# A change to a kernel

A Trainium2 kernel in Tile for eight cores. Each change is traced through the code before it is run; then its result is given, and at the end why.

## The inputs

From the reference program:

~~~python
kernel_name = 'mk_decoder_postln_d1_seqx_r4_7a6b06'
~~~

The reference program's inputs, by name, type and shape, before any split over the cores:

~~~text
x: bfloat16 [16, 256, 512]
ctx_2048: bfloat16 [16, 256, 512]
L0_attn_Wq: bfloat16 [512, 512]
L0_attn_Wk: bfloat16 [512, 512]
L0_attn_Wv: bfloat16 [512, 512]
L0_attn_Wo: bfloat16 [512, 512]
L0_attn_lambda_q1: bfloat16 [16]
L0_attn_lambda_k1: bfloat16 [16]
L0_attn_lambda_q2: bfloat16 [16]
L0_attn_lambda_k2: bfloat16 [16]
L0_attn_subln_weight: bfloat16 [32]
L0_xattn_Wq: bfloat16 [256, 256]
L0_xattn_bq: bfloat16 [256]
L0_xattn_Wk: bfloat16 [256, 256]
L0_xattn_bk: bfloat16 [256]
L0_xattn_Wv: bfloat16 [256, 256]
L0_xattn_bv: bfloat16 [256]
L0_xattn_Wo: bfloat16 [256, 256]
L0_xattn_bo: bfloat16 [256]
L0_ffn_W_up: bfloat16 [2048, 512]
L0_ffn_W_gate: bfloat16 [2048, 512]
L0_ffn_W_down: bfloat16 [512, 2048]
~~~

## The kernel

This version passes the check below.

~~~python
import math
import concourse.bass as bass
from concourse import mybir
from concourse.masks import make_identity
AF = mybir.ActivationFunctionType
ALU = mybir.AluOpType
AX = mybir.AxisListType
F32 = mybir.dt.float32
BF = mybir.dt.bfloat16
I32 = mybir.dt.int32
C8 = ("core_a", "core_b", "hbm")
GROUPS = [list(range(8))]
LAMBDA_INIT = 0.8 - 0.6 * math.exp(-0.3 * 12)
def input_shard_spec():
    return {
        "x": (C8, None, None),
        "ctx_2048": (C8, None, None),
        "L0_ffn_W_up": (C8, None),
        "L0_ffn_W_gate": (C8, None),
        "L0_ffn_W_down": (None, C8),
    }
class Kernel:
    def __init__(self, tc, ins, outs, const, work, pt_pool, sc, pv, mm):
        self.tc, self.nc, self.ins, self.outs = tc, tc.nc, ins, outs
        self.const, self.work, self.pt_pool = const, work, pt_pool
        self.sc, self.pv, self.mm = sc, pv, mm
    def load_t(self, name, ap, rows, cols):
        t = self.const.tile([128, cols // 128, rows], BF, name=name)
        self.nc.sync.dma_start_transpose(out=t[:], in_=ap)
        return t
    def setup(self):
        nc, c, ins = self.nc, self.const, self.ins
        self.xT = [None, None]
        self.xT[0] = self.load_t("xT0", ins["x"][0], 256, 512)
        self.wqT = c.tile([128, 4, 512], BF, name="wqT")
        self.wkT = c.tile([128, 4, 512], BF, name="wkT")
        for lo, hi in ((0, 128), (128, 512)):
            nc.sync.dma_start_transpose(out=self.wqT[:, :, lo:hi], in_=ins["L0_attn_Wq"][lo:hi, :])
            nc.sync.dma_start_transpose(out=self.wkT[:, :, lo:hi], in_=ins["L0_attn_Wk"][lo:hi, :])
            if lo == 0:
                self.wvT = self.load_t("wvT", ins["L0_attn_Wv"][:, :], 512, 512)
        self.xT[1] = self.load_t("xT1", ins["x"][1], 256, 512)
        lam = c.tile([16, 4], BF, name="lam")
        for i, n in enumerate(("q1", "k1", "q2", "k2")):
            nc.gpsimd.dma_start(out=lam[:, i:i + 1], in_=ins["L0_attn_lambda_" + n].rearrange("(p o) -> p o", o=1))
        self.bqk = c.tile([128, 2, 2], BF, name="bqk")
        for i, n in enumerate(("bq", "bk")):
            nc.gpsimd.dma_start(out=self.bqk[:, i, :], in_=ins["L0_xattn_" + n].rearrange("(j p) -> p j", p=128))
        self.bvb = c.tile([128, 256], BF, name="bvb")
        nc.gpsimd.dma_start(out=self.bvb[:], in_=ins["L0_xattn_bv"].rearrange("(o f) -> o f", o=1).partition_broadcast(128))
        subw = c.tile([128, 1], BF, name="subw")
        for q in range(4):
            nc.gpsimd.dma_start(out=subw[32 * q:32 * q + 32, :], in_=ins["L0_attn_subln_weight"].rearrange("(p o) -> p o", o=1))
        self.bo = c.tile([128, 256], BF, name="bo")
        nc.gpsimd.memset(self.bo[:], 0.0)
        nc.gpsimd.dma_start(out=self.bo[0:1, :], in_=ins["L0_xattn_bo"].rearrange("(o f) -> o f", o=1))
        self.ones0 = c.tile([128, 512], BF, name="ones0")
        nc.gpsimd.memset(self.ones0[:], 0.0)
        nc.gpsimd.memset(self.ones0[0:1, :], 1.0)
        self.xn, self.cx = [], []
        for b in range(2):
            self.xn.append(c.tile([128, 2, 512], BF, name=f"xn{b}"))
            self.cx.append(c.tile([128, 2, 512], BF, name=f"cx{b}"))
        self.mask = c.tile([128, 2], F32, name="mask")
        nc.vector.memset(self.mask[:, 0:1], 0.0)
        nc.vector.memset(self.mask[:, 1:2], 1.0)
        for q in range(4):
            nc.vector.memset(self.mask[32 * q:32 * q + 16, 0:1], 1.0)
            nc.vector.memset(self.mask[32 * q:32 * q + 16, 1:2], 0.0)
        self.ident = c.tile([128, 128], BF, name="ident")
        make_identity(nc, self.ident[:])
        self.ones = c.tile([128, 128], F32, name="ones")
        nc.gpsimd.memset(self.ones[:], 1.0)
        self.mhalf = c.tile([128, 2], F32, name="mhalf")
        nc.gpsimd.memset(self.mhalf[:], -0.5)
        self.vA = [c.tile([128, 2, 16, 33], BF, name=f"vA{b}") for b in range(2)]
        self.vX = [c.tile([128, 4, 16, 17], BF, name=f"vX{b}") for b in range(2)]
        for b in range(2):
            nc.gpsimd.memset(self.vA[b][:, :, :, 32:33], 1.0)
            nc.gpsimd.memset(self.vX[b][:, :, :, 16:17], 1.0)
        lp = c.tile([16, 2], F32, name="lp")
        lv = lam[:].rearrange("p (a b) -> p a b", b=2)
        nc.vector.tensor_tensor(lp[:], lv[:, :, 0], lv[:, :, 1], ALU.mult)
        ps = self.mm.tile([128, 512], F32, name="mm")
        nc.tensor.matmul(ps[:, 0:2], self.ones[0:16, :], lp[:], start=True, stop=True)
        le = c.tile([128, 2], F32, name="le")
        nc.scalar.activation(le[:], ps[:, 0:2], AF.Exp)
        self.neglam = c.tile([128, 1], F32, name="neglam")
        nc.vector.scalar_tensor_tensor(self.neglam[:], le[:, 1:2], -LAMBDA_INIT, le[:, 0:1], ALU.add, ALU.subtract)
        self.subw = c.tile([128, 1], F32, name="subwf")
        nc.vector.tensor_scalar(self.subw[:], subw[:], 1.0 - LAMBDA_INIT, None, ALU.mult)
        self.bqkf = c.tile([128, 2, 2], F32, name="bqkf")
        nc.vector.tensor_copy(self.bqkf[:], self.bqk[:])
    def setup_late(self):
        ins = self.ins
        nc, c = self.nc, self.const
        self.woT = self.load_t("woT", ins["L0_attn_Wo"][:, :], 512, 512)
        nc.gpsimd.tensor_scalar(self.woT[:], self.woT[:], self.subw[:, 0:1], None, ALU.mult)
        self.xwqT = self.load_t("xwqT", ins["L0_xattn_Wq"][:, :], 256, 256)
        self.xwkT = self.load_t("xwkT", ins["L0_xattn_Wk"][:, :], 256, 256)
        self.xwvT = self.load_t("xwvT", ins["L0_xattn_Wv"][:, :], 256, 256)
        self.xwoT = self.load_t("xwoT", ins["L0_xattn_Wo"][:, :], 256, 256)
        for t, n, b in ((self.xn, "x", 0), (self.cx, "ctx_2048", 0), (self.xn, "x", 1), (self.cx, "ctx_2048", 1)):
            nc.sync.dma_start(out=t[b][:], in_=ins[n][b].rearrange("(a p) e -> p a e", p=128))
        self.raw = c.tile([128, 3, 1024], BF, name="raw")
        for i, (n, rows, cols) in enumerate((("up", 256, 512), ("gate", 256, 512), ("down", 512, 256))):
            nc.sync.dma_start_transpose(
                out=self.raw[:, i, :].rearrange("p (k r) -> p k r", r=rows), in_=ins["L0_ffn_W_" + n][:, :])
    def ffn_weights(self):
        tc, nc, c = self.tc, self.nc, self.const
        junk = c.tile([128, 1024], BF, name="junk")
        part = c.tile([128, 3], F32, name="part")
        for i in range(3):
            nc.vector.scalar_tensor_tensor(junk[:], self.raw[:, i, :], -1.0, self.raw[:, i, :], ALU.mult, ALU.max, accum_out=part[:, i:i + 1])
        ps = self.mm.tile([128, 512], F32, name="mm")
        nc.tensor.matmul(ps[:, 0:3], self.ones[:], part[:], start=True, stop=True)
        mine = c.tile([128, 8], F32, name="mine")
        nc.vector.memset(mine[:], 0.0)
        nc.vector.tensor_copy(mine[:, 0:3], ps[:, 0:3])
        every = c.tile([128, 8, 8], F32, name="every")
        with tc.collective(replica_groups=GROUPS, shared_outs=[every[:]], sems=1) as cc:
            n = cc.remote_dma_broadcast_einops(every[:], mine[:], remote_sem=cc.sems[0], repeat="R p f -> S p R f")
            cc.wait_inc(cc.sems[0], n, acquire=[every[:]])
        tot = c.tile([128, 8], F32, name="tot")
        nc.vector.tensor_reduce(tot[:], every[:].rearrange("p r f -> p f r"), AX.X, ALU.add)
        s = c.tile([128, 3], F32, name="s")
        nc.vector.tensor_scalar(s[:], tot[:, 0:3], 1.0 / (2048 * 512), 1e-8, ALU.mult, ALU.add)
        thr = c.tile([128, 2, 3], F32, name="thr")
        nc.vector.tensor_scalar(thr[:, 0, :], s[:], 0.5, None, ALU.mult)
        nc.vector.tensor_scalar(thr[:, 1, :], s[:], -0.5, None, ALU.mult)
        self.hsu = thr[:, 0, 0:1]
        cs = c.tile([128, 1], F32, name="cs")
        nc.vector.tensor_tensor(cs[:], thr[:, 0, 0:1], s[:, 1:2], ALU.mult)
        self.cs = c.tile([128, 1], F32, name="cs2")
        nc.vector.tensor_tensor(self.cs[:], cs[:], s[:, 2:3], ALU.mult)
        yield 200
        q = self.raw
        for i in range(3):
            nc.vector.tensor_scalar(junk[:], q[:, i, :], thr[:, 0, i:i + 1], None, ALU.is_gt)
            nc.vector.tensor_scalar(q[:, i, :], q[:, i, :], thr[:, 1, i:i + 1], None, ALU.is_lt)
            nc.vector.tensor_tensor(q[:, i, :], junk[:], q[:, i, :], ALU.subtract)
        self.wg = c.tile([128, 8, 3, 1024], BF, name="wg")
        with tc.collective(replica_groups=GROUPS, shared_outs=[self.wg[:]], sems=1) as cc:
            n = cc.remote_dma_broadcast_einops(self.wg[:], q[:], remote_sem=cc.sems[0], repeat="R p a f -> S p R a f")
            cc.wait_inc(cc.sems[0], n, acquire=[self.wg[:]])
        yield 100
    def rsqrt(self, v, n):
        nc, w = self.nc, self.work
        y = w.tile([128, n], F32, name=f"rs_y{n}")
        t = w.tile([128, n], F32, name=f"rs_t{n}")
        if n <= 2:
            nc.gpsimd.tensor_tensor(y[:], v, self.mhalf[:, 0:n], ALU.pow)
            return y
        nc.vector.tensor_scalar(t[:].bitcast(I32), v.bitcast(I32), 1, None, ALU.logical_shift_right)
        nc.vector.tensor_scalar(y[:].bitcast(I32), t[:].bitcast(I32), -1.0, float(0x5F3759DF), ALU.mult, ALU.add)
        for _ in range(3):
            nc.vector.tensor_tensor(t[:], y[:], y[:], ALU.mult)
            nc.vector.scalar_tensor_tensor(t[:], t[:], -0.5, v, ALU.mult, ALU.mult)
            nc.vector.scalar_tensor_tensor(y[:], t[:], 1.5, y[:], ALU.add, ALU.mult)
        return y
    def layernorm(self, ps, out):
        nc, w = self.nc, self.work
        st = w.tile([128, 6], F32, name="ln_st")
        mv = w.tile([128, 2], F32, name="ln_mv")
        ve = w.tile([128, 1], F32, name="ln_ve")
        nc.vector.bn_stats(st[:], ps)
        nc.vector.bn_aggr(mv[:], st[:])
        nc.vector.tensor_scalar(ve[:], mv[:, 1:2], 1e-5, None, ALU.add)
        r = self.rsqrt(ve[:], 1)
        nc.vector.tensor_scalar(out, ps, mv[:, 0:1], r[:, 0:1], ALU.subtract, ALU.mult)
    def a_proj_qk(self, b, j):
        nc, c = self.nc, self.const
        xT = self.xT[b]
        for which, wT in (("q", self.wqT), ("k", self.wkT)):
            ps = self.mm.tile([128, 512], F32, name="mm")
            for k in range(4):
                nc.tensor.matmul(ps[:, 0:256], wT[:, k, j * 128:j * 128 + 128], xT[:, k, :], start=k == 0, stop=k == 3)
            if which == "q":
                t = c.tile([128, 2, 256], BF, name=f"qA{b}{j}")
                for s in range(2):
                    nc.vector.tensor_scalar(t[:, s, :], ps[:, 0:256], self.mask[:, s:s + 1], None, ALU.mult)
                self.qA[b, j] = t
            else:
                t = c.tile([128, 256], BF, name=f"kA{b}{j}")
                nc.vector.tensor_copy(t[:], ps[:, 0:256])
                self.kA[b, j] = t
            yield 440
    def a_proj_v(self, b):
        nc = self.nc
        for st in range(2):
            ps = self.mm.tile([128, 512], F32, name="mm")
            for k in range(4):
                nc.tensor.matmul(ps[:], self.xT[b][:, k, st * 128:st * 128 + 128], self.wvT[:, k, :], start=k == 0, stop=k == 3)
            nc.vector.tensor_copy(self.vA[b][:, st, :, 0:32], ps[:].rearrange("p (h e) -> p h e", e=32))
            yield 860
    def a_steps(self, b):
        nc, w = self.nc, self.work
        at = self.const.tile([128, 2, 16, 32], BF, name=f"at{b}")
        self.at[b] = at
        def pv_work(j, qp, pT):
            o = self.pv.tile([128, 2, 2, 2, 33], F32, name="pv")
            for tt in range(2):
                for hh in range(2):
                    h = 4 * j + 2 * qp + hh
                    for s in range(2):
                        for st in range(2):
                            nc.tensor.matmul(o[:, tt, hh, s, :], pT[:, st, hh, s, tt * 128:tt * 128 + 128],
                                             self.vA[b][:, st, h, :], start=st == 0, stop=st == 1)
                if tt == 0:
                    yield
            h0 = 4 * j + 2 * qp
            r = w.tile([128, 2, 2, 2], F32, name="a_r")
            nc.vector.reciprocal(r[:], o[:, :, :, :, 32])
            a2 = w.tile([128, 2, 2, 32], F32, name="a_2")
            a1 = w.tile([128, 2, 2, 32], F32, name="a_1")
            rr = [r[:, :, :, s:s + 1].broadcast_to([128, 2, 2, 32]) for s in range(2)]
            nc.vector.scalar_tensor_tensor(a2[:], o[:, :, :, 1, 0:32], self.neglam[:, 0:1], rr[1], ALU.mult, ALU.mult)
            nc.vector.tensor_tensor(a1[:], o[:, :, :, 0, 0:32], rr[0], ALU.mult)
            nc.vector.tensor_tensor(at[:, :, h0:h0 + 2, :], a1[:], a2[:], ALU.add)
            yield
        for j in range(4):
            for qp in range(2):
                q, kk = self.qA[b, j], self.kA[b, j]
                pT = self.pt_pool.tile([128, 2, 2, 2, 256], BF, name="pT")
                for st in range(2):
                    sc = self.sc.tile([128, 2, 512], F32, name="sc")
                    for hh in range(2):
                        r = 32 * (2 * qp + hh)
                        nc.tensor.matmul(sc[:, hh, :], kk[r:r + 32, st * 128:st * 128 + 128],
                                         q[r:r + 32].rearrange("p s t -> p (s t)"), start=True, stop=True, tile_position=(r, 0))
                    nc.scalar.activation(pT[:, st].rearrange("p h s t -> p (h s t)"), sc[:].rearrange("p h t -> p (h t)"), AF.Exp, scale=0.25)
                    yield
                self.pv_queue.append(pv_work(j, qp, pT))
    def a_post(self, b):
        nc, w = self.nc, self.work
        at = self.at[b]
        an = w.tile([128, 2, 512], BF, name="an")
        for tt in range(2):
            sq = w.tile([128, 16, 32], BF, name="sq")
            nc.vector.tensor_tensor(sq[:], at[:, tt], at[:, tt], ALU.mult)
            ms = w.tile([128, 16], F32, name="ms")
            nc.vector.tensor_reduce(ms[:], sq[:], AX.X, ALU.add)
            nc.vector.tensor_scalar(ms[:], ms[:], 1.0 / 32, 1e-5, ALU.mult, ALU.add)
            r = self.rsqrt(ms[:], 16)
            nc.vector.tensor_tensor(an[:, tt].rearrange("p (h e) -> p h e", e=32), at[:, tt], r[:].unsqueeze(2).broadcast_to([128, 16, 32]), ALU.mult)
            yield 0
        yield 0
        yield 0
        pt = self.mm.tile([128, 4, 256], BF, name="mm")
        for tt in range(2):
            for k in range(4):
                nc.tensor.transpose(pt[:, k, tt * 128:tt * 128 + 128], an[:, tt, k * 128:k * 128 + 128], self.ident[:])
        aT = w.tile([128, 4, 256], BF, name="tT")
        nc.vector.tensor_copy(aT[:], pt[:])
        yield 560
        x1 = self.const.tile([128, 2, 512], BF, name=f"x1{b}")
        self.x1[b] = x1
        for tt in range(2):
            ps = self.mm.tile([128, 512], F32, name="mm")
            for k in range(4):
                nc.tensor.matmul(ps[:], aT[:, k, tt * 128:tt * 128 + 128], self.woT[:, k, :], start=k == 0, stop=False)
            nc.tensor.matmul(ps[:], self.ident[:], self.xn[b][:, tt, :], start=False, stop=True)
            self.layernorm(ps[:], x1[:, tt, :])
            yield 1100
    def x_kv(self, b):
        nc, c = self.nc, self.const
        cx = self.cx[b]
        for j in range(2):
            ps = self.mm.tile([128, 512], F32, name="mm")
            for k in range(2):
                nc.tensor.matmul(ps[:], self.xwkT[:, k, j * 128:j * 128 + 128], cx[:, k, :], start=k == 0, stop=k == 1)
            t = c.tile([128, 512], BF, name=f"kX{b}{j}")
            nc.vector.tensor_scalar(t[:], ps[:], self.bqkf[:, 1, j:j + 1], None, ALU.add)
            self.kX[b, j] = t
            yield 430
        for st in range(4):
            ps = self.mm.tile([128, 512], F32, name="mm")
            for k in range(2):
                nc.tensor.matmul(ps[:, 0:256], cx[:, k, st * 128:st * 128 + 128], self.xwvT[:, k, :], start=k == 0, stop=k == 1)
            nc.vector.tensor_tensor(self.vX[b][:, st, :, 0:16], ps[:, 0:256].rearrange("p (h e) -> p h e", e=16),
                                    self.bvb[:].rearrange("p (h e) -> p h e", e=16), ALU.add)
            yield 220
    def x_q(self, b):
        nc = self.nc
        for j in range(2):
            ps = self.mm.tile([128, 512], F32, name="mm")
            for k in range(2):
                nc.tensor.matmul(ps[:], self.xwqT[:, k, j * 128:j * 128 + 128], self.x1[b][:, k, :], start=k == 0, stop=k == 1)
            t = self.const.tile([128, 2, 512], BF, name=f"qX{b}{j}")
            for s in range(2):
                nc.vector.tensor_scalar(t[:, s, :], ps[:], self.bqkf[:, 0, j:j + 1], self.mask[:, s:s + 1], ALU.add, ALU.mult)
            self.qX[b, j] = t
            yield 430
    def x_steps(self, b):
        nc, w = self.nc, self.work
        on = self.const.tile([128, 4, 2, 4, 2, 16], BF, name=f"at{b}")
        self.on[b] = on
        state = {}
        def pv_work(j, par, qp, pT):
            if qp == 0:
                state["o"] = self.pv.tile([128, 4, 4, 17], F32, name="pv")
            o = state["o"]
            for hh in range(2):
                qd = 2 * qp + hh
                h = 8 * j + 2 * qd + par
                for tt in range(4):
                    for st in range(4):
                        nc.tensor.matmul(o[:, tt, qd, :], pT[:, st, hh, tt * 128:tt * 128 + 128], self.vX[b][:, st, h, :],
                                         start=st == 0, stop=st == 3)
                    if tt % 2 == 1 and (hh, tt) != (1, 3):
                        yield
            if qp == 1:
                r = w.tile([128, 4, 4], F32, name="x_r")
                nc.vector.reciprocal(r[:], o[:, :, :, 16])
                nc.vector.tensor_tensor(on[:, :, j, :, par, :], o[:, :, :, 0:16], r[:].unsqueeze(3).broadcast_to([128, 4, 4, 16]), ALU.mult)
            yield
        for j in range(2):
            for par in range(2):
                for qp in range(2):
                    kk, q = self.kX[b, j], self.qX[b, j]
                    pT = self.pt_pool.tile([128, 4, 2, 512], BF, name="pT")
                    for st in range(4):
                        sc = self.sc.tile([128, 2, 512], F32, name="sc")
                        for hh in range(2):
                            r = 32 * (2 * qp + hh)
                            nc.tensor.matmul(sc[:, hh, :], kk[r:r + 32, st * 128:st * 128 + 128], q[r:r + 32, par, :],
                                             start=True, stop=True, tile_position=(r, 0))
                        nc.scalar.activation(pT[:, st].rearrange("p h t -> p (h t)"), sc[:].rearrange("p h t -> p (h t)"), AF.Exp, scale=0.25)
                        yield
                    self.pv_queue.append(pv_work(j, par, qp, pT))
    def x_post(self, b):
        nc, w = self.nc, self.work
        on, x1 = self.on[b], self.x1[b]
        pt = self.mm.tile([128, 2, 512], BF, name="mm")
        onf = on[:].rearrange("p t j q a e -> p t (j q a e)")
        for tt in range(4):
            for j in range(2):
                nc.tensor.transpose(pt[:, j, tt * 128:tt * 128 + 128], onf[:, tt, j * 128:j * 128 + 128], self.ident[:])
        oT = w.tile([128, 2, 512], BF, name="tT")
        nc.vector.tensor_copy(oT[:], pt[:])
        yield 560
        x2 = self.const.tile([128, 2, 512], BF, name=f"x2{b}")
        self.x2[b] = x2
        for ot in range(2):
            ps = self.mm.tile([128, 512], F32, name="mm")
            for k in range(2):
                nc.tensor.matmul(ps[:], self.xwoT[:, k, ot * 128:ot * 128 + 128], oT[:, k, :], start=k == 0, stop=False)
            nc.tensor.matmul(ps[:], self.bo[:, ot * 128:ot * 128 + 128], self.ones0[:], start=False, stop=False)
            nc.tensor.matmul(ps[:], self.ident[:], x1[:, ot, :], start=False, stop=True)
            self.layernorm(ps[:], x2[:, ot, :])
            yield 860
        yield 0
        yield 0
        x2T = w.tile([128, 4, 256], BF, name="tT")
        pt = self.mm.tile([128, 4, 256], BF, name="mm")
        for tt in range(2):
            for k in range(4):
                nc.tensor.transpose(pt[:, k, tt * 128:tt * 128 + 128], x2[:, tt, k * 128:k * 128 + 128], self.ident[:])
        nc.vector.tensor_copy(x2T[:], pt[:])
        self.x2T[b] = x2T
        yield 560
    def ffn(self, b, last):
        nc, w = self.nc, self.work
        x2, x2T = self.x2[b], self.x2T[b]
        hT = self.const.tile([128, 16, 256], BF, name="hT")
        for R in range(8):
            if last:
                pair = self.sc.tile([128, 2, 512], F32, name="sc")
                pu, pg = pair[:, 0, :], pair[:, 1, :]
            else:
                pu_t = self.mm.tile([128, 512], F32, name="mm")
                pg_t = self.mm.tile([128, 512], F32, name="mm")
                pu, pg = pu_t[:], pg_t[:]
            for i, p in ((0, pu), (1, pg)):
                wv = self.wg[:, R, i, :].rearrange("p (k r) -> p k r", r=256)
                for half in range(2):
                    for k in range(4):
                        nc.tensor.matmul(p[:, half * 256:half * 256 + 256], wv[:, k, half * 128:half * 128 + 128], x2T[:, k, :],
                                         start=k == 0, stop=k == 3)
                    yield 440
                if i == 0:
                    th = w.tile([128, 512], F32, name="th")
                    nc.scalar.activation(th[:], pu, AF.Tanh, scale=self.hsu)
                    a = w.tile([128, 512], F32, name="silu")
                    nc.vector.scalar_tensor_tensor(a[:], th[:], 1.0, pu, ALU.add, ALU.mult)
                else:
                    nc.vector.scalar_tensor_tensor(hT[:, 2 * R:2 * R + 2, :].rearrange("p a t -> p (a t)"), pg, self.cs[:, 0:1], a[:], ALU.mult, ALU.mult)
        for tt in range(2):
            ps = self.mm.tile([128, 512], F32, name="mm")
            for et in range(16):
                wd = self.wg[:, et // 2, 2, :].rearrange("p (a d) -> p a d", a=2)
                nc.tensor.matmul(ps[:], hT[:, et, tt * 128:tt * 128 + 128], wd[:, et % 2, :], start=et == 0, stop=False)
                if et % 2 == 1:
                    yield 430
            nc.tensor.matmul(ps[:], self.ident[:], x2[:, tt, :], start=False, stop=True)
            y = w.tile([128, 512], BF, name="y")
            self.layernorm(ps[:], y[:])
            self.send(b, tt, y)
            yield 220
    def run(self):
        self.qA, self.kA, self.at, self.x1, self.kX, self.qX, self.on, self.x2, self.x2T = ({} for _ in range(9))
        self.pv_queue = []
        def drain(g):
            for _ in g:
                pass
        def after(slot, *gens):
            return (slot, gens)
        drain(self.a_proj_qk(0, 0))
        drain(self.a_proj_v(0))
        plan = [
            after(0, self.a_proj_qk(0, 1), self.a_proj_qk(0, 2), self.a_proj_qk(0, 3)),
            after(6, self.a_proj_qk(1, 0), self.a_proj_v(1), self.a_proj_qk(1, 1), self.a_proj_qk(1, 2), self.a_proj_qk(1, 3)),
            after(14, self.x_kv(0)),
            after(19, lambda: self.a_post(0), lambda: self.x_q(0)),
            after(28, self.ffn_weights()),
            after(34, self.x_kv(1)),
            after(38, lambda: self.a_post(1), lambda: self.x_q(1)),
            after(69, lambda: self.x_post(0), lambda: self.ffn(0, False)),
        ]
        todo = []
        for slot, gens in plan:
            todo += [(slot, g) for g in gens]
        budget = 0
        slot = 0
        for steps in (self.a_steps(0), self.a_steps(1), self.x_steps(0), self.x_steps(1)):
            for _ in steps:
                while self.pv_queue:
                    if next(self.pv_queue[0], "end") == "end":
                        self.pv_queue.pop(0)
                        continue
                    break
                budget = min(budget + 450, 900)
                while budget > 0 and todo and todo[0][0] <= slot:
                    g = todo[0][1]
                    if callable(g):
                        g = g()
                        todo[0] = (todo[0][0], g)
                    cost = next(g, None)
                    if cost is None:
                        todo.pop(0)
                    else:
                        budget -= max(cost, 100)
                slot += 1
        for g in self.pv_queue:
            drain(g)
        for _, g in todo:
            drain(g() if callable(g) else g)
        drain(self.x_post(1))
        drain(self.ffn(1, True))
    def send(self, b, tt, y):
        tc, nc = self.tc, self.nc
        yg = self.work.tile([128, 8, 512], BF, name="yg")
        with tc.collective(replica_groups=GROUPS, shared_outs=[yg[:]], sems=1) as cc:
            n = cc.remote_dma_broadcast_einops(yg[:], y[:], remote_sem=cc.sems[0], repeat="R p f -> S p R f")
            cc.wait_inc(cc.sems[0], n, acquire=[yg[:]])
        out = self.outs[0].rearrange("(r b) (a p) e -> b a p r e", b=2, p=128)
        nc.sync.dma_start(out=out[b, tt], in_=yg[:])
def kernel(tc, ins, outs):
    nc = tc.nc
    P = bass.MemoryType.PSUM
    with (
        nc.allow_non_contiguous_dma("small parameter vectors"),
        tc.tile_pool(name="const", bufs=1) as const,
        tc.tile_pool(name="work", bufs=2) as work,
        tc.tile_pool(name="pt", bufs=3) as pt_pool,
        tc.tile_pool(name="sc", bufs=2, space=P) as sc,
        tc.tile_pool(name="pv", bufs=2, space=P) as pv,
        tc.tile_pool(name="mm", bufs=2, space=P) as mm,
    ):
        k = Kernel(tc, ins, outs, const, work, pt_pool, sc, pv, mm)
        k.setup()
        k.setup_late()
        k.run()
~~~

## The check

Each version is built for the chip and then run in the instruction-level simulator with its race detector on. The run must end, and the outputs must be finite and agree with the reference within bounds. A version can fail by a data race, a semaphore race, a deadlock, NaN or inf, wrong values, a read of memory that it has not written, or a refusal by the build. The simulator fills memory that was never written with NaN and refuses most reads of bytes that still belong to an earlier tile. Tile gives a tile its slot at its first write; tiles of one tag take their slots in the order in which the code first writes them, while other ready work may be reordered; a deadlock over slots is found when the kernel is built.

## Change 1, to the kernel above

~~~diff
--- before.py
+++ after.py
@@ -31,6 +31,9 @@
     def setup(self):
         nc, c, ins = self.nc, self.const, self.ins
         self.xT = [None, None]
+        lam = c.tile([16, 4], BF, name="lam")
+        for i, n in enumerate(("q1", "k1", "q2", "k2")):
+            nc.scalar.dma_start(out=lam[:, i:i + 1], in_=ins["L0_attn_lambda_" + n].rearrange("(p o) -> p o", o=1))
         self.xT[0] = self.load_t("xT0", ins["x"][0], 256, 512)
         self.wqT = c.tile([128, 4, 512], BF, name="wqT")
         self.wkT = c.tile([128, 4, 512], BF, name="wkT")
@@ -40,9 +43,6 @@
             if lo == 0:
                 self.wvT = self.load_t("wvT", ins["L0_attn_Wv"][:, :], 512, 512)
         self.xT[1] = self.load_t("xT1", ins["x"][1], 256, 512)
-        lam = c.tile([16, 4], BF, name="lam")
-        for i, n in enumerate(("q1", "k1", "q2", "k2")):
-            nc.gpsimd.dma_start(out=lam[:, i:i + 1], in_=ins["L0_attn_lambda_" + n].rearrange("(p o) -> p o", o=1))
         self.bqk = c.tile([128, 2, 2], BF, name="bqk")
         for i, n in enumerate(("bq", "bk")):
             nc.gpsimd.dma_start(out=self.bqk[:, i, :], in_=ins["L0_xattn_" + n].rearrange("(j p) -> p j", p=128))
@@ -112,6 +112,7 @@
         part = c.tile([128, 3], F32, name="part")
         for i in range(3):
             nc.vector.scalar_tensor_tensor(junk[:], self.raw[:, i, :], -1.0, self.raw[:, i, :], ALU.mult, ALU.max, accum_out=part[:, i:i + 1])
+            yield 0, 2
         ps = self.mm.tile([128, 512], F32, name="mm")
         nc.tensor.matmul(ps[:, 0:3], self.ones[:], part[:], start=True, stop=True)
         mine = c.tile([128, 8], F32, name="mine")
@@ -133,17 +134,18 @@
         nc.vector.tensor_tensor(cs[:], thr[:, 0, 0:1], s[:, 1:2], ALU.mult)
         self.cs = c.tile([128, 1], F32, name="cs2")
         nc.vector.tensor_tensor(self.cs[:], cs[:], s[:, 2:3], ALU.mult)
-        yield 200
+        yield 100, 4
         q = self.raw
         for i in range(3):
             nc.vector.tensor_scalar(junk[:], q[:, i, :], thr[:, 0, i:i + 1], None, ALU.is_gt)
             nc.vector.tensor_scalar(q[:, i, :], q[:, i, :], thr[:, 1, i:i + 1], None, ALU.is_lt)
             nc.vector.tensor_tensor(q[:, i, :], junk[:], q[:, i, :], ALU.subtract)
+            yield 0, 2
         self.wg = c.tile([128, 8, 3, 1024], BF, name="wg")
         with tc.collective(replica_groups=GROUPS, shared_outs=[self.wg[:]], sems=1) as cc:
             n = cc.remote_dma_broadcast_einops(self.wg[:], q[:], remote_sem=cc.sems[0], repeat="R p a f -> S p R a f")
             cc.wait_inc(cc.sems[0], n, acquire=[self.wg[:]])
-        yield 100
+        yield 0, 0
     def rsqrt(self, v, n):
         nc, w = self.nc, self.work
         y = w.tile([128, n], F32, name=f"rs_y{n}")
@@ -167,6 +169,7 @@
         nc.vector.bn_aggr(mv[:], st[:])
         nc.vector.tensor_scalar(ve[:], mv[:, 1:2], 1e-5, None, ALU.add)
         r = self.rsqrt(ve[:], 1)
+        yield
         nc.vector.tensor_scalar(out, ps, mv[:, 0:1], r[:, 0:1], ALU.subtract, ALU.mult)
     def a_proj_qk(self, b, j):
         nc, c = self.nc, self.const
@@ -184,7 +187,7 @@
                 t = c.tile([128, 256], BF, name=f"kA{b}{j}")
                 nc.vector.tensor_copy(t[:], ps[:, 0:256])
                 self.kA[b, j] = t
-            yield 440
+            yield 440, 0
     def a_proj_v(self, b):
         nc = self.nc
         for st in range(2):
@@ -192,11 +195,12 @@
             for k in range(4):
                 nc.tensor.matmul(ps[:], self.xT[b][:, k, st * 128:st * 128 + 128], self.wvT[:, k, :], start=k == 0, stop=k == 3)
             nc.vector.tensor_copy(self.vA[b][:, st, :, 0:32], ps[:].rearrange("p (h e) -> p h e", e=32))
-            yield 860
+            yield 860, 0
     def a_steps(self, b):
         nc, w = self.nc, self.work
         at = self.const.tile([128, 2, 16, 32], BF, name=f"at{b}")
-        self.at[b] = at
+        ms = self.const.tile([128, 2, 16], F32, name=f"ms{b}")
+        self.at[b], self.ms[b] = at, ms
         def pv_work(j, qp, pT):
             o = self.pv.tile([128, 2, 2, 2, 33], F32, name="pv")
             for tt in range(2):
@@ -217,7 +221,11 @@
             nc.vector.scalar_tensor_tensor(a2[:], o[:, :, :, 1, 0:32], self.neglam[:, 0:1], rr[1], ALU.mult, ALU.mult)
             nc.vector.tensor_tensor(a1[:], o[:, :, :, 0, 0:32], rr[0], ALU.mult)
             nc.vector.tensor_tensor(at[:, :, h0:h0 + 2, :], a1[:], a2[:], ALU.add)
+            sq = w.tile([128, 2, 2, 32], F32, name="a_sq")
+            nc.gpsimd.tensor_tensor(sq[:], at[:, :, h0:h0 + 2, :], at[:, :, h0:h0 + 2, :], ALU.mult)
             yield
+            nc.vector.tensor_reduce(ms[:, :, h0:h0 + 2], sq[:], AX.X, ALU.add)
+            self.a_done[b] += 1
         for j in range(4):
             for qp in range(2):
                 q, kk = self.qA[b, j], self.kA[b, j]
@@ -233,35 +241,38 @@
                 self.pv_queue.append(pv_work(j, qp, pT))
     def a_post(self, b):
         nc, w = self.nc, self.work
-        at = self.at[b]
-        an = w.tile([128, 2, 512], BF, name="an")
-        for tt in range(2):
-            sq = w.tile([128, 16, 32], BF, name="sq")
-            nc.vector.tensor_tensor(sq[:], at[:, tt], at[:, tt], ALU.mult)
-            ms = w.tile([128, 16], F32, name="ms")
-            nc.vector.tensor_reduce(ms[:], sq[:], AX.X, ALU.add)
-            nc.vector.tensor_scalar(ms[:], ms[:], 1.0 / 32, 1e-5, ALU.mult, ALU.add)
-            r = self.rsqrt(ms[:], 16)
-            nc.vector.tensor_tensor(an[:, tt].rearrange("p (h e) -> p h e", e=32), at[:, tt], r[:].unsqueeze(2).broadcast_to([128, 16, 32]), ALU.mult)
-            yield 0
-        yield 0
-        yield 0
-        pt = self.mm.tile([128, 4, 256], BF, name="mm")
-        for tt in range(2):
-            for k in range(4):
-                nc.tensor.transpose(pt[:, k, tt * 128:tt * 128 + 128], an[:, tt, k * 128:k * 128 + 128], self.ident[:])
-        aT = w.tile([128, 4, 256], BF, name="tT")
-        nc.vector.tensor_copy(aT[:], pt[:])
-        yield 560
+        at, ms = self.at[b], self.ms[b]
+        aT = self.const.tile([128, 4, 256], BF, name=f"aT{b}")
+        for half in range(2):
+            while self.a_done[b] < 4 * half + 4:
+                yield 0, 1
+            m = w.tile([128, 2, 8], F32, name="a_ms")
+            nc.vector.tensor_scalar(m[:], ms[:, :, 8 * half:8 * half + 8], 1.0 / 32, 1e-5, ALU.mult, ALU.add)
+            r = self.rsqrt(m[:].rearrange("p a h -> p (a h)"), 16)
+            an = w.tile([128, 2, 256], BF, name="an")
+            nc.vector.tensor_tensor(an[:].rearrange("p a (h e) -> p a h e", e=32), at[:, :, 8 * half:8 * half + 8, :],
+                                    r[:].rearrange("p (a h) -> p a h", a=2).unsqueeze(3).broadcast_to([128, 2, 8, 32]), ALU.mult)
+            yield 0, 2
+            pt = self.mm.tile([128, 2, 256], BF, name="mm")
+            for tt in range(2):
+                for k in range(2):
+                    nc.tensor.transpose(pt[:, k, tt * 128:tt * 128 + 128], an[:, tt, k * 128:k * 128 + 128], self.ident[:])
+            nc.vector.tensor_copy(aT[:, 2 * half:2 * half + 2, :], pt[:])
+            yield 280, 1
         x1 = self.const.tile([128, 2, 512], BF, name=f"x1{b}")
         self.x1[b] = x1
         for tt in range(2):
             ps = self.mm.tile([128, 512], F32, name="mm")
+            nc.tensor.matmul(ps[:], self.ident[:], self.xn[b][:, tt, :], start=True, stop=False)
             for k in range(4):
-                nc.tensor.matmul(ps[:], aT[:, k, tt * 128:tt * 128 + 128], self.woT[:, k, :], start=k == 0, stop=False)
-            nc.tensor.matmul(ps[:], self.ident[:], self.xn[b][:, tt, :], start=False, stop=True)
-            self.layernorm(ps[:], x1[:, tt, :])
-            yield 1100
+                nc.tensor.matmul(ps[:], aT[:, k, tt * 128:tt * 128 + 128], self.woT[:, k, :], start=False, stop=k == 3)
+            fin = self.layernorm(ps[:], x1[:, tt, :])
+            next(fin)
+            yield 1100, 1
+            next(fin, None)
+        yield 0, 1
+        yield from self.x_q(b)
+        self.x_ready[b] = True
     def x_kv(self, b):
         nc, c = self.nc, self.const
         cx = self.cx[b]
@@ -272,14 +283,14 @@
             t = c.tile([128, 512], BF, name=f"kX{b}{j}")
             nc.vector.tensor_scalar(t[:], ps[:], self.bqkf[:, 1, j:j + 1], None, ALU.add)
             self.kX[b, j] = t
-            yield 430
+            yield 430, 0
         for st in range(4):
             ps = self.mm.tile([128, 512], F32, name="mm")
             for k in range(2):
                 nc.tensor.matmul(ps[:, 0:256], cx[:, k, st * 128:st * 128 + 128], self.xwvT[:, k, :], start=k == 0, stop=k == 1)
             nc.vector.tensor_tensor(self.vX[b][:, st, :, 0:16], ps[:, 0:256].rearrange("p (h e) -> p h e", e=16),
                                     self.bvb[:].rearrange("p (h e) -> p h e", e=16), ALU.add)
-            yield 220
+            yield 220, 0
     def x_q(self, b):
         nc = self.nc
         for j in range(2):
@@ -290,7 +301,7 @@
             for s in range(2):
                 nc.vector.tensor_scalar(t[:, s, :], ps[:], self.bqkf[:, 0, j:j + 1], self.mask[:, s:s + 1], ALU.add, ALU.mult)
             self.qX[b, j] = t
-            yield 430
+            yield 430, 0
     def x_steps(self, b):
         nc, w = self.nc, self.work
         on = self.const.tile([128, 4, 2, 4, 2, 16], BF, name=f"at{b}")
@@ -313,6 +324,7 @@
                 r = w.tile([128, 4, 4], F32, name="x_r")
                 nc.vector.reciprocal(r[:], o[:, :, :, 16])
                 nc.vector.tensor_tensor(on[:, :, j, :, par, :], o[:, :, :, 0:16], r[:].unsqueeze(3).broadcast_to([128, 4, 4, 16]), ALU.mult)
+                self.x_done[b] += 1
             yield
         for j in range(2):
             for par in range(2):
@@ -331,40 +343,43 @@
     def x_post(self, b):
         nc, w = self.nc, self.work
         on, x1 = self.on[b], self.x1[b]
-        pt = self.mm.tile([128, 2, 512], BF, name="mm")
+        oT = w.tile([128, 2, 512], BF, name="tT")
         onf = on[:].rearrange("p t j q a e -> p t (j q a e)")
-        for tt in range(4):
-            for j in range(2):
-                nc.tensor.transpose(pt[:, j, tt * 128:tt * 128 + 128], onf[:, tt, j * 128:j * 128 + 128], self.ident[:])
-        oT = w.tile([128, 2, 512], BF, name="tT")
-        nc.vector.tensor_copy(oT[:], pt[:])
-        yield 560
+        for j in range(2):
+            while self.x_done[b] < 2 * j + 2:
+                yield 0, 1
+            pt = self.mm.tile([128, 512], BF, name="mm")
+            for tt in range(4):
+                nc.tensor.transpose(pt[:, tt * 128:tt * 128 + 128], onf[:, tt, j * 128:j * 128 + 128], self.ident[:])
+            nc.vector.tensor_copy(oT[:, j, :], pt[:])
+            yield 280, 1
         x2 = self.const.tile([128, 2, 512], BF, name=f"x2{b}")
         self.x2[b] = x2
+        x2T = w.tile([128, 4, 256], BF, name="tT")
         for ot in range(2):
             ps = self.mm.tile([128, 512], F32, name="mm")
+            nc.tensor.matmul(ps[:], self.bo[:, ot * 128:ot * 128 + 128], self.ones0[:], start=True, stop=False)
+            nc.tensor.matmul(ps[:], self.ident[:], x1[:, ot, :], start=False, stop=False)
             for k in range(2):
-                nc.tensor.matmul(ps[:], self.xwoT[:, k, ot * 128:ot * 128 + 128], oT[:, k, :], start=k == 0, stop=False)
-            nc.tensor.matmul(ps[:], self.bo[:, ot * 128:ot * 128 + 128], self.ones0[:], start=False, stop=False)
-            nc.tensor.matmul(ps[:], self.ident[:], x1[:, ot, :], start=False, stop=True)
-            self.layernorm(ps[:], x2[:, ot, :])
-            yield 860
-        yield 0
-        yield 0
-        x2T = w.tile([128, 4, 256], BF, name="tT")
-        pt = self.mm.tile([128, 4, 256], BF, name="mm")
+                nc.tensor.matmul(ps[:], self.xwoT[:, k, ot * 128:ot * 128 + 128], oT[:, k, :], start=False, stop=k == 1)
+            fin = self.layernorm(ps[:], x2[:, ot, :])
+            next(fin)
+            yield 860, 1
+            next(fin, None)
+        yield 0, 1
         for tt in range(2):
+            pt = self.mm.tile([128, 4, 128], BF, name="mm")
             for k in range(4):
-                nc.tensor.transpose(pt[:, k, tt * 128:tt * 128 + 128], x2[:, tt, k * 128:k * 128 + 128], self.ident[:])
-        nc.vector.tensor_copy(x2T[:], pt[:])
+                nc.tensor.transpose(pt[:, k, :], x2[:, tt, k * 128:k * 128 + 128], self.ident[:])
+            nc.vector.tensor_copy(x2T[:, :, tt * 128:tt * 128 + 128], pt[:])
         self.x2T[b] = x2T
-        yield 560
-    def ffn(self, b, last):
+        yield 560, 1
+    def ffn(self, b):
         nc, w = self.nc, self.work
         x2, x2T = self.x2[b], self.x2T[b]
         hT = self.const.tile([128, 16, 256], BF, name="hT")
         for R in range(8):
-            if last:
+            if self.tail:
                 pair = self.sc.tile([128, 2, 512], F32, name="sc")
                 pu, pg = pair[:, 0, :], pair[:, 1, :]
             else:
@@ -377,7 +392,8 @@
                     for k in range(4):
                         nc.tensor.matmul(p[:, half * 256:half * 256 + 256], wv[:, k, half * 128:half * 128 + 128], x2T[:, k, :],
                                          start=k == 0, stop=k == 3)
-                    yield 440
+                    if half == 0:
+                        yield 440, 0
                 if i == 0:
                     th = w.tile([128, 512], F32, name="th")
                     nc.scalar.activation(th[:], pu, AF.Tanh, scale=self.hsu)
@@ -385,68 +401,94 @@
                     nc.vector.scalar_tensor_tensor(a[:], th[:], 1.0, pu, ALU.add, ALU.mult)
                 else:
                     nc.vector.scalar_tensor_tensor(hT[:, 2 * R:2 * R + 2, :].rearrange("p a t -> p (a t)"), pg, self.cs[:, 0:1], a[:], ALU.mult, ALU.mult)
+                yield 440, 0
         for tt in range(2):
             ps = self.mm.tile([128, 512], F32, name="mm")
+            nc.tensor.matmul(ps[:], self.ident[:], x2[:, tt, :], start=True, stop=False)
             for et in range(16):
                 wd = self.wg[:, et // 2, 2, :].rearrange("p (a d) -> p a d", a=2)
-                nc.tensor.matmul(ps[:], hT[:, et, tt * 128:tt * 128 + 128], wd[:, et % 2, :], start=et == 0, stop=False)
-                if et % 2 == 1:
-                    yield 430
-            nc.tensor.matmul(ps[:], self.ident[:], x2[:, tt, :], start=False, stop=True)
+                nc.tensor.matmul(ps[:], hT[:, et, tt * 128:tt * 128 + 128], wd[:, et % 2, :], start=False, stop=et == 15)
+                if et % 2 == 1 and et != 15:
+                    yield 430, 0
             y = w.tile([128, 512], BF, name="y")
-            self.layernorm(ps[:], y[:])
+            fin = self.layernorm(ps[:], y[:])
+            next(fin)
+            yield 430, 0
+            next(fin, None)
             self.send(b, tt, y)
-            yield 220
     def run(self):
-        self.qA, self.kA, self.at, self.x1, self.kX, self.qX, self.on, self.x2, self.x2T = ({} for _ in range(9))
+        self.qA, self.kA, self.at, self.ms, self.x1, self.kX, self.qX, self.on, self.x2, self.x2T = ({} for _ in range(10))
         self.pv_queue = []
+        self.a_done, self.x_done, self.x_ready = [0, 0], [0, 0], [False, False]
+        self.tail = False
         def drain(g):
             for _ in g:
                 pass
-        def after(slot, *gens):
-            return (slot, gens)
+        slot = 0
+        budget = 0
+        bg = []
+        def turn(ns):
+            nonlocal budget
+            budget = min(budget + ns, ns + 400)
+            for e in list(bg):
+                if callable(e[1]):
+                    if e[0] > slot or not e[2]():
+                        continue
+                    e[1] = e[1]()
+                while budget > 0 and e[0] <= slot:
+                    r = next(e[1], None)
+                    if r is None:
+                        bg.remove(e)
+                        break
+                    budget -= r[0]
+                    e[0] = max(e[0], slot + r[1])
+                if budget <= 0:
+                    break
+        def pv_chunk():
+            while self.pv_queue:
+                if next(self.pv_queue[0], "end") == "end":
+                    self.pv_queue.pop(0)
+                    continue
+                break
+        yes = lambda: True
         drain(self.a_proj_qk(0, 0))
-        drain(self.a_proj_v(0))
-        plan = [
-            after(0, self.a_proj_qk(0, 1), self.a_proj_qk(0, 2), self.a_proj_qk(0, 3)),
-            after(6, self.a_proj_qk(1, 0), self.a_proj_v(1), self.a_proj_qk(1, 1), self.a_proj_qk(1, 2), self.a_proj_qk(1, 3)),
-            after(14, self.x_kv(0)),
-            after(19, lambda: self.a_post(0), lambda: self.x_q(0)),
-            after(28, self.ffn_weights()),
-            after(34, self.x_kv(1)),
-            after(38, lambda: self.a_post(1), lambda: self.x_q(1)),
-            after(69, lambda: self.x_post(0), lambda: self.ffn(0, False)),
+        bg += [
+            [1, lambda: self.a_proj_qk(0, 1), yes],
+            [1, lambda: self.a_proj_qk(0, 2), yes],
+            [1, lambda: self.a_proj_qk(0, 3), yes],
+            [5, lambda: self.a_proj_qk(1, 0), yes],
+            [5, lambda: self.a_proj_v(1), yes],
+            [9, lambda: self.a_post(0), lambda: self.a_done[0] >= 4],
+            [5, lambda: self.a_proj_qk(1, 1), yes],
+            [5, lambda: self.x_kv(0), yes],
+            [5, lambda: self.a_proj_qk(1, 2), yes],
+            [5, lambda: self.a_proj_qk(1, 3), yes],
+            [25, lambda: self.a_post(1), lambda: self.a_done[1] >= 4],
+            [26, lambda: self.ffn_weights(), yes],
+            [34, lambda: self.x_kv(1), yes],
+            [40, lambda: self.x_post(0), lambda: self.x_done[0] >= 2],
+            [40, lambda: self.ffn(0), lambda: 0 in self.x2T],
+            [76, lambda: self.x_post(1), lambda: self.x_done[1] >= 2],
+            [76, lambda: self.ffn(1), lambda: 1 in self.x2T],
         ]
-        todo = []
-        for slot, gens in plan:
-            todo += [(slot, g) for g in gens]
-        budget = 0
-        slot = 0
-        for steps in (self.a_steps(0), self.a_steps(1), self.x_steps(0), self.x_steps(1)):
+        for steps, ready in ((self.a_steps(0), lambda: True), (self.a_steps(1), lambda: (1, 0) in self.kA),
+                             (self.x_steps(0), lambda: self.x_ready[0]), (self.x_steps(1), lambda: self.x_ready[1])):
+            while not ready():
+                pv_chunk()
+                turn(800)
+                slot += 1
             for _ in steps:
-                while self.pv_queue:
-                    if next(self.pv_queue[0], "end") == "end":
-                        self.pv_queue.pop(0)
-                        continue
-                    break
-                budget = min(budget + 450, 900)
-                while budget > 0 and todo and todo[0][0] <= slot:
-                    g = todo[0][1]
-                    if callable(g):
-                        g = g()
-                        todo[0] = (todo[0][0], g)
-                    cost = next(g, None)
-                    if cost is None:
-                        todo.pop(0)
-                    else:
-                        budget -= max(cost, 100)
+                if slot == 1:
+                    drain(self.a_proj_v(0))
+                pv_chunk()
+                turn(450)
                 slot += 1
-        for g in self.pv_queue:
-            drain(g)
-        for _, g in todo:
-            drain(g() if callable(g) else g)
-        drain(self.x_post(1))
-        drain(self.ffn(1, True))
+        self.tail = True
+        while self.pv_queue or bg:
+            if self.pv_queue:
+                drain(self.pv_queue.pop(0))
+            turn(900)
+            slot += 1
     def send(self, b, tt, y):
         tc, nc = self.tc, self.nc
         yg = self.work.tile([128, 8, 512], BF, name="yg")
@@ -468,6 +510,8 @@
         tc.tile_pool(name="mm", bufs=2, space=P) as mm,
     ):
         k = Kernel(tc, ins, outs, const, work, pt_pool, sc, pv, mm)
-        k.setup()
-        k.setup_late()
-        k.run()
+        E = mybir.EngineType
+        with tc.manual_schedule(engines={E.PE, E.Activation, E.DVE}):
+            k.setup()
+            k.setup_late()
+            k.run()
~~~

### Trace

1. The hunks in order.
   - The `lam` loads move to the front, on the ACT queue.
   - `ffn_weights` gets more yields, now pairs (cost, delay).
   - `layernorm` becomes a generator that stops before its last `tensor_scalar`, so its `ps` (tag "mm", 2 bufs), `ln_mv` and `rs_y1` live across a yield.
   - `a_steps` gains `ms{b}`, a Pool square `a_sq`, a DVE reduce and `a_done`.
   - `a_post` works by halves, with `aT{b}` in const, the residual matmul first, and `x_q` at its end.
   - `x_post` transposes per `j` and per `tt`; `oT` and `x2T` share "tT".
   - `ffn` chooses its PSUM by `self.tail`.
   - `run` gets the `bg` scheduler.
   - `kernel` fixes the order on PE, Activation and DVE by `manual_schedule`.

2. `lam`: four `nc.scalar.dma_start` of [16,1] columns, same dtype on both sides, so HWDGE is allowed by the Trainium skill's DMA page. The first reader is `nc.vector.tensor_tensor(lp[:], ...)`, later in `setup`. ACT issues the DMAs before its `Exp` on `le`, so no cycle runs through `lp`. Closed.

3. Does every caller run the generator `layernorm` to its end? `a_post`, `x_post` and `ffn` each do `fin = ...; next(fin)`, yield, `next(fin, None)`. Nothing reads `x1`, `x2` or `y` before the second `next` of its own `tt`. Closed.

4. Are keys present when the steps need them? `a_steps(0)` takes `qA[0,j]` at slot 4j, `a_steps(1)` takes `qA[1,j]` at 16+4j. The budget by hand, `min(budget + 450, 850)`:
   - Slot 0 leaves 450, since every entry has slot at least 1. Slot 1: 850, `qk(0,1)` spends 440 twice, leaving -30. Needed at 4.
   - Slots 2 and 3 do `qk(0,2)`, needed at 8; slots 4 and 5 do `qk(0,3)`, needed at 12.
   - Slots 5 and 6 do `qk(1,0)`, needed at 16. `a_proj_v(1)` runs at 7 and 9.
   - `a_done[0]` reaches 4 at slot 10: pv n takes chunks at 2n+2, 2n+3, and its tail at 2n+4. `a_post(0)` starts at 11 and is delayed to 13; `qk(1,1)` runs at 11 and 12, needed at 20.
   - `x_kv(0)` runs at 14 to 17. `a_done[0]` is 8 at 18. `qk(1,2)` runs at 18 and 19, needed at 24.
   - `qk(1,3)`: q at 20; `a_post(0)` spends 1100 at 21 and at 24; k comes at 26, with 160 left before it. Needed at 28. Tight, but present.
   - `x_q(0)` runs at 27 and 28, `x_ready[0]` at 29; `x_steps(0)` begins at 32.
   - `x_kv(1)` opens at 34, and `a_done[1]` is 8 at 34; both end long before 64.
   No missing key.

5. Can a held `ps` deadlock the two "mm" slots under the fixed order? Tile takes a slot at first write; a cycle needs both slots held while a third tile is written ahead of the releasing op. At slot 21 `a_post(0)` holds one with budget -990; slots 22 and 23 run nothing in `bg`. At 24 it stands first in the list and finishes `fin` before the next tile. The same at 24 to 26. Entries such as `a_proj_qk`, `x_kv` and `x_q` write and read their tile within one trip, so one free slot suffices for them.
   `ffn(0)` holds one tile at a yield: `pu` is read by Tanh and DVE before `pg` is first written. Its delay is 0, so it runs until the budget is spent and `x_post(1)`, later in the list, cannot enter until `ffn(0)` is removed. `a_post(1)` ends well before `x_done[0] >= 2` at slot 51. Two holders never meet with a third. Closed.

6. Does any ACT, PE or DVE order cycle through pT (3 bufs) or pv (2)? pT n is first written at step 2n; pv n-3 is issued complete by 2n-3, ahead of it on PE. In `x_steps` there are four steps per pT and four yields per `pv_work`; rates match. `a_proj_v(0)` is drained at slot 1, before the first pv chunk at slot 2. Closed.

7. `a_sq`: Pool reads `at` in SBUF and writes SBUF f32, no PSUM. The DVE reduce of [128,2,2,32] fills `ms[:, :, h0:h0+2]`; `a_done += 1` follows it, and four counts cover heads 0 to 7. `a_post` reads `ms[:, :, 0:8]` after that. Two bufs, and the reduce of n precedes the square of n+1. Closed.

8. Index maps. In `a_post`, `an` column k*128 of a half is feature 256*half + 128k, and `aT[:, 2*half + k]` matches row block 2*half + k of `woT`. `r` is flattened "(a h)" both ways. In `x_post`, `x_done >= 2j+2` means both `par` of `j` are written, as `onf[..., j*128:...]` reads. `x2T[:, k, tt*128:...]` is filled from `pt[:, k, :]`. Values stay the same up to rounding.

9. Accumulation groups: the first matmul is now the identity or `bo` one, `start=True` over [128,512], a whole bank; later ones have `start=False`, and the last has `stop`. By the Trainium skill's PSUM page, `first_mm` clears only its own bank and quadrants, and groups interleaved across yields sit in separate tiles. Closed.

10. Reused tags. `at{b}` is reused by `on`, 1024 elements each; the first write of `on` follows `a_post(b)` through `x_ready`. "tT": `oT(1)` is written after `ffn(0)` ended in code order, and `x2T(0)` is released by PE work already issued. `hT` has one buffer, and `ffn(1)` starts after `ffn(0)`.

11. Termination: in the tail `pv_queue` is drained first, so `x_done[1]` reaches 4, and the `yield 0, 1` loops end as `slot` grows. `self.tail` is read once per R, so a pair is not split between pools. The `sc` users have been issued by then.

12. The SBUF change: `aT0`, `aT1` add 4 KiB, `a_sq` and `ms` about 1.3 KiB; the smaller `an` and the dropped `sq` return 4 KiB. Small growth.

13. The riskiest access is `layernorm`'s late read of `ps` while other work takes "mm". The line `budget -= r[0]` with cost 1100, and the holder's place ahead in `bg`, close it. The forecast is a pass, with the remaining doubt on fixed order and slots.

Verdict before the run: it passes the check (chance of passing: 83 in 100).

### Result

The version was refused by the build.

~~~text
ValueError: Not enough space for pool "pt" with 24 kb per partition, max_allocated=0 in MemoryType.SB. There was 23.8125 kb per partition left
Pool allocated at kernel.py:545
~~~

## Trying a fix

The build has 23.8125 kb per partition left when it places pool "pt", whose three `pT` tiles of [128, 4, 2, 512] bf16 need 24 kb. The shortage is 0.1875 kb, or 192 bytes. The change adds 4096 bytes in const for `aT0` and `aT1`, 256 for `ms0` and `ms1`, and 1024 in work for two float32 `a_sq` buffers. Halving `an` returns 2048 bytes and dropping the old `sq` returns 2048, so net growth is 1280 bytes. Step 12 named this growth but never set it against the room left. A repair must free at least 192 bytes. Storing `a_sq` as bf16 frees 512 and restores the removed `sq`'s dtype; the half-wise `aT`, the three `pT` buffers and the fixed order remain.

~~~diff
--- before.py
+++ after.py
@@ -222,5 +222,5 @@
             nc.vector.tensor_tensor(a1[:], o[:, :, :, 0, 0:32], rr[0], ALU.mult)
             nc.vector.tensor_tensor(at[:, :, h0:h0 + 2, :], a1[:], a2[:], ALU.add)
-            sq = w.tile([128, 2, 2, 32], F32, name="a_sq")
+            sq = w.tile([128, 2, 2, 32], BF, name="a_sq")
             nc.gpsimd.tensor_tensor(sq[:], at[:, :, h0:h0 + 2, :], at[:, :, h0:h0 + 2, :], ALU.mult)
             yield
~~~

Two `a_sq` buffers shrink from 1024 to 512 bytes in all, so 24.3125 kb should remain for the 24 kb of "pt". The squares are rounded to bf16 as in the kernel that passed, and the reduce still writes float32 `ms`, so the bounds should hold. Waits and slot order do not change. The space refusal may have hidden a fault in the fixed engine order or the held "mm" tiles, which is the remaining risk. Chance of passing: 84 in 100.

The patched version passed the check.

The run confirms that `a_sq` in bf16 gives "pt" enough room, and that the held "mm" tiles and the fixed order pass the check. It was not run on a chip. The patch cures the fault for the check, because the pool "work" really is smaller. It gives up the float32 rounding of the squares, which the passing kernel's bf16 `sq` did not have either. `aT0` and `aT1` are another place where memory could be saved.

## Why change 1 failed

A pool is refused when its bytes per partition exceed what the pools opened before it leave. The rule comes from the build's own message, and "pt" is opened after "const" and "work". Before the change a spare of 1,088 bytes protected these lines, and the net growth exceeds that. The Trainium skill's SBUF page puts the usable space at about 208 KiB per partition.

On a chip. The build refuses this version, so no program exists and nothing reaches a chip.

The trace in hindsight. Step 12 went wrong. It says "`aT0`, `aT1` add 4 KiB, `a_sq` and `ms` about 1.3 KiB; the smaller `an` and the dropped `sq` return 4 KiB. Small growth." The terms are right, but the step never formed the total of the pools.

The printed shapes allow it. With each tile padded to 32 bytes, the passing kernel's "const" comes to about 147,360 bytes and its "work" to about 39,808. Against 208 KiB, or 212,992 bytes, that leaves about 25,824. The message implies 25,664, so this sum is 160 bytes off. Yet 25,824 − 1,280 = 24,544 is already below the 24,576 that "pt" needs. Without the padding the sum would have seemed to fit.

Step 13 named a different risk and left space out. The orders in steps 4 to 6 were first run in the patched version, which passed with them unchanged.

To carry over. When a change adds a tile name, enlarges a tile or raises the `bufs` of an SBUF pool, add up every SBUF pool in bytes with padding against the usable SBUF, even if the net growth is near 1 KiB. Here the spare was only 1,088 bytes.
